# A change to a kernel

A Trainium2 kernel in raw Bass. Each change is traced through the code before it is run; then its result is given, and at the end why.

## The inputs

The reference program's inputs, by name, type and shape:

~~~text
x: float32 [32, 128, 128]
ctx_1024: float32 [32, 128, 128]
L0_attn_wq: float32 [16, 128, 8]
L0_attn_bq: float32 [16, 1, 8]
L0_attn_wk: float32 [16, 128, 8]
L0_attn_bk: float32 [16, 1, 8]
L0_attn_wv: float32 [16, 128, 8]
L0_attn_bv: float32 [16, 1, 8]
L0_attn_wo: float32 [128, 128]
L0_attn_bo: float32 [128]
L0_xattn_Wk: float32 [8, 8]
L0_xattn_Wq: float32 [8, 8]
L0_xattn_Wv: float32 [8, 8]
L0_xattn_Wo: float32 [128, 128]
L0_ffn_W1: float32 [512, 128]
L0_ffn_b1: float32 [512]
L0_ffn_W2: float32 [128, 512]
L0_ffn_b2: float32 [128]
~~~

## The kernel

This version passes the check below. Parts that the changes do not touch are left out, as marked.

~~~python
import struct
from contextlib import ExitStack
import concourse.bass as bass
from concourse import mybir
F32 = mybir.dt.float32
F16 = mybir.dt.float16
BF16 = mybir.dt.bfloat16
ALU = mybir.AluOpType
ACT = mybir.ActivationFunctionType
AXX = mybir.AxisListType.X
AX2 = mybir.AxisListType.XY
RMAX = bass.bass_isa.ReduceOp.max
B, S, D, H, E = 32, 128, 128, 16, 8
FF = 512
HALVES = 2
HH = H // HALVES
HQ = 4
PAIR = 2 * S
PAIRS = B // 2
# ... lines 20 to 23 left out
GROUPS_HALF = GROUPS // HALVES
GROUP_ROWS = 32
MAX_AT = GROUP_ROWS - 1
ROW_STEP = 4
MROW = 256.0
MROW_PAIR = struct.unpack("<f", struct.pack("<HH", 0x5C00, 0x5C00))[0]
Q_PARTS = (0, 0, 1)
K_PARTS = (0, 1, 0)
MAGIC = 12582912.0
NAMES = ("sq", "sk", "cq", "ck")
# ... lines 34 to 38 left out
RNG, TOP, SC, INV, ZR, ZU, ZP, LO, HI, OUT, ROUT, EOUT = range(12)
# ... lines 40 to 43 left out
LEAD_PAIRS = 5
ORDER = [("S", i) for i in range(LEAD_PAIRS)]
for _i in range(PAIRS - LEAD_PAIRS):
    ORDER += [("C", _i), ("S", LEAD_PAIRS + _i)]
ORDER += [("C", _i) for _i in range(PAIRS - LEAD_PAIRS, PAIRS)]
RING = 4
# ... lines 50 to 59 stand in the diff
class Task:
    def __init__(self, kind, m, pos):
        self.kind, self.m, self.pos = kind, m, pos
# ... lines 63 to 68 stand in the diff
    @property
    def k(self):
        return "sk" if self.kind == "S" else "ck"
SEQ = [Task(kind, 2 * i + half, 2 * at + half) for at, (kind, i) in enumerate(ORDER) for half in range(2)]
S_POS = {t.m: t.pos for t in SEQ if t.kind == "S"}
C_POS = {t.m: t.pos for t in SEQ if t.kind == "C"}
S_FIRST = {S_POS[2 * i]: i for i in range(PAIRS)}
# ... lines 76 to 85 stand in the diff
def decoder_layer(nc, xT, xN, cT, cN, wq, wk, wv, bq, bk, bv, woT_u, bo, Wk, Wq, Wv, woT_x,
                  w1T, b1, w2T, b2, out):
    with ExitStack() as ctx:
        def sb(name, shape, dt=F32):
            return ctx.enter_context(nc.sbuf_tensor(name, shape, dt))
        def sem(name):
            return ctx.enter_context(nc.semaphore(name))
        ident, ident_b = sb("ident", [128, 128]), sb("ident_b", [128, 128], BF16)
        head_mask = sb("head_mask", [128, H, E])
        wq_sb, wk_sb, wv_sb = sb("wq_sb", [128, D]), sb("wk_sb", [128, D]), sb("wv_sb", [128, D])
        wq_g, wk_g = sb("wq_g", [128, D]), sb("wk_g", [128, D])
        bqk_row, one_cell, bqk_sb = sb("bqk_row", [1, 2, D]), sb("one_cell", [1, 1]), sb("bqk_sb", [128, 2])
        bv_sb = sb("bv_sb", [128, 1])
        bv_wide = sb("bv_wide", [128, 128])
        wo_self, wo_cross, wo_raw = sb("wo_self", [128, D]), sb("wo_cross", [128, D]), sb("wo_raw", [128, D])
# ... lines 101 to 105 left out
        eps_col, magic_col = sb("eps_col", [128, 1]), sb("magic_col", [128, 1])
        minus_half = sb("minus_half", [128, 1])
        w1_sb, w2_sb = sb("w1_sb", [128, FF]), sb("w2_sb", [128, FF])
        w1_q, w2_q = sb("w1_q", [128, FF], BF16), sb("w2_q", [128, FF], BF16)
        w_abs, ones_2 = sb("w_abs", [128, 2]), sb("ones_2", [2, 128])
        w_top, w_top_diag = sb("w_top", [2, 1]), sb("w_top_diag", [2, 2])
# ... lines 112 to 115 left out
        xT_in = [sb(f"xT_in{i}", [128, PAIR]) for i in range(LOADS)]
# ... lines 117 to 119 left out
        x_bias = [sb(f"x_bias{i}", [128, 2, D]) for i in range(RING)]
        q_full, k_full, ck_full = sb("q_full", [128, PAIR]), sb("k_full", [128, PAIR]), sb("ck_full", [128, PAIR])
        cq_full = [sb(f"cq_full{i}", [128, PAIR]) for i in range(RING)]
        parts = {n: sb(f"parts_{n}", [128, 2, PAIR], F16) for n in NAMES}
# ... lines 124 to 126 left out
        stack = {n: [w.bitcast(F16).rearrange("r (a t) -> r a t", a=HQ) for w in stack_words[n]] for n in NAMES}
        x1_all = arena_q[:, 0:B * D].rearrange("p (b d) -> p b d", b=B)
        v_words = {"S": arena_q[:, B * D:2 * B * D], "C": arena_h[:, RING * 4 * words:RING * 4 * words + B * D]}
        v_tile = H * 32
        def v_aug(kind, ring, half):
            at = (2 * ring + half) * v_tile
            return v_words[kind][:, at:at + v_tile].rearrange("p (h c) -> p h c", h=H)
        def v_places(words_, i, first, count):
            return words_.rearrange("p (b i j c) -> p b i j c", i=2, j=4, c=32)[:, :, i, :, first:first + count]
        def v_pair(kind, ring):
            return v_words[kind][:, 2 * ring * v_tile:2 * (ring + 1) * v_tile]
# ... lines 138 to 150 stand in the diff
        hq = arena_q[:, :].bitcast(BF16).rearrange("p (c t) -> p c t", c=NHC)
        xqT = sb("xqT", [128, B * S], BF16)
        x_magic = [sb(f"x_magic{i}", [128, CH]) for i in range(2)]
        x_int = [sb(f"x_int{i}", [128, CH], BF16) for i in range(2)]
        ext = [sb(f"ext{i}", [128, 2]) for i in range(2)]
# ... lines 156 to 162 left out
        ps = ctx.enter_context(nc.psum_tensor("ps", [128, 8 * 512], F32))
        def bank(i, n=1):
# ... lines 165 to 167 left out
        ps_u = bank(4)
        ps_t = bank(5)
        ps_x = bank(6)
        ps_o = bank(7)
# ... lines 172 to 174 left out
        s_xT = [sem(f"xT_landed{i}") for i in range(LOADS)]
# ... lines 176 to 178 left out
        s_stack = {n: [sem(f"stack_{n}{i}_landed") for i in range(RING)] for n in NAMES}
        s_maxrow = [sem(f"max_row_landed{i}") for i in range(2)]
        s_out = [sem(f"out_stored{i}") for i in range(4)]
        b_turned, b_ready = sem("bq_bk_turned"), sem("bq_bk_ready")
        wg_ready, cleared, c_cleared = sem("group_weights_ready"), sem("self_stacks_cleared"), sem("cross_stacks_cleared")
        masks, columns, v_ready = sem("masks_ready"), sem("columns_ready"), sem("v_tiles_ready")
        mask_step, v_zeroed = sem("mask_step"), sem("v_zeroed")
        v0_zeroed, v0_ready = sem("first_v_zeroed"), sem("first_v_ready")
        blks, pe_setup, folded = sem("blocks_ready"), sem("setup_products_done"), sem("folded_weights_ready")
        w_ready, w_step, dve_step = sem("w_abs_ready"), sem("w_quant_step"), sem("dve_step")
        p1, p2, pv = sem("scores_done"), sem("shifted_done"), sem("pv_done")
        mt, tu, ta, oo, tx = (sem("max_turned"), sem("u_turned"), sem("att_turned"), sem("o_done"),
                              sem("x1_turned"))
        pqk, pvv, pck = sem("qk_projected"), sem("v_projected"), sem("ck_projected")
        mx, rs, an, yy, bs, ag = (sem("max_done"), sem("recip_done"), sem("att_done"), sem("y_done"),
                                  sem("stats_done"), sem("mean_var_done"))
        ve, rq, xn = sem("var_eps_done"), sem("rstd_done"), sem("x_new_done")
        ex, mte, ue, tae, txe = (sem("exp_done"), sem("max_rows_out"), sem("u_out"), sem("attT_out"),
                                 sem("cq_full_out"))
        eqk, evv, eck = sem("qk_full_out"), sem("v_out"), sem("ck_full_out")
        split_hi = {n: sem(f"split_hi_{n}") for n in NAMES}
        split_done = {n: sem(f"split_{n}") for n in NAMES}
        xb, vc, mm = sem("x_bias_done"), sem("v_ctx_done"), sem("min_max_done")
# ... lines 202 to 204 left out
        w_turned, w_diag, w_shared = sem("w_abs_turned"), sem("w_abs_diagonal"), sem("w_abs_shared")
# ... lines 206 to 219 left out
        def by_group(tile):
            return tile.rearrange("p (e g a) -> p g e a", g=GROUPS, a=HQ)
        def in_groups(tile):
            return tile.rearrange("p (g e a) -> p g e a", g=GROUPS, a=HQ)
        def need(eng, semaphore, count):
            if count > 0:
                eng.wait_ge(semaphore, count)
        def landed(i, ring, each=16):
            return (i // ring + 1) * each
# ... lines 229 to 236 left out
        def _(sp):
# ... lines 238 to 276 left out
            def ffn_loads():
                sp.dma_start(w1_sb[:, :], w1T).then_inc(w_ffn, 16)
# ... lines 279 to 282 left out
            def slot(k):
                nxt = task(k + 1)
                self_fill, cross_fill = S_FIRST.get(k + FILL_AT), C_FIRST.get(k + FILL_AT)
                if self_fill is not None:
                    if self_fill < RING:
                        sp.wait_ge(cleared, 1 if self_fill == 0 else 2)
# ... lines 289 to 292 left out
                if cross_fill is not None:
# ... lines 294 to 296 left out
                    fill("ck", K_PARTS, cross_fill)
                if nxt is not None:
                    sp.wait_ge(mte, nxt.pos + 1)
                    sp.dma_start(stack[nxt.q][nxt.ring][MAX_AT::GROUP_ROWS, :, nxt.half * S:nxt.half * S + S],
                                 max_rows[nxt.par][:, :]).then_inc(s_maxrow[nxt.par], 16)
                if self_fill is not None and self_fill > 0:
# ... lines 303 to 313 stand in the diff
            for g in range(NG):
                if g < NG - 1:
                    sp.wait_ge(f_za, g + 1)
                else:
                    sp.wait_ge(f_zd, 1)
# ... lines 319 to 322 left out
        def _(pool):
# ... lines 324 to 329 left out
            pool.memset(magic_col[:, :], MAGIC).then_inc(columns, 1)
# ... lines 331 to 335 left out
            pool.affine_select(out=head_mask[:, :, :], in_=head_mask[:, :, :], compare_op=ALU.is_ge, fill=0.0,
                               base=0, pattern=[[-E, H], [0, E]], channel_multiplier=1).then_inc(mask_step, 1)
# ... lines 338 to 340 left out
            def v_ones(words_):
                for i in range(2):
                    last = pool.memset(v_places(words_, i, 16 * i + E, E), 1.0)
                last.then_inc(v_ready, 1)
            rest = v_words["S"][:, 2 * v_tile:]
# ... lines 346 to 348 left out
            def blocks():
# ... lines 350 to 355 left out
                for b in range(2):
                    for i in range(2):
                        pool.tensor_tensor(places[:, b, i, :, :], small_w[:, 2, :].unsqueeze(1).broadcast_to([128, 4, E]),
                                           masked[:, b, i, :, :], ALU.mult)
                pool.wait_ge(w_out, 16 * 3)
                pool.tensor_tensor(bv_wide[:, :], bv_sb[:, 0:1].broadcast_to([128, 128]),
                                   zero_col[:, 0:1].broadcast_to([128, 128]), ALU.add).then_inc(blks, 1)
            def cross_ring(r):
                pool.memset(v_pair("C", r), 0.0).then_inc(v_zeroed, 1)
                pool.memset(stack_words["ck"][r], MROW_PAIR)
                pool.memset(stack_words["cq"][r], 0.0).then_inc(c_cleared, 1)
# ... lines 367 to 386 stand in the diff
                    if i == 0:
# ... lines 388 to 394 stand in the diff
                if i is not None:
                    pool.wait_ge(s_cN[i % LOADS], landed(i, LOADS))
                    if i >= RING:
                        pool.wait_ge(pv, 2 * C_POS[2 * (i - RING) + 1] + 2)
                    src = cN_in[i % LOADS][:, :, :].rearrange("p h (b i j e) -> p (h b) i j e", b=2, i=2, j=4)
                    for col in range(2):
                        dst = v_places(v_pair("C", i % RING), col, 16 * col, E)
                        last = pool.tensor_tensor(dst, src[:, :, col, :, :],
# ... lines 403 to 409 stand in the diff
                i = C_FIRST.get(k + CK_AT)
                if i is not None:
                    pool.wait_ge(eck, i + 1)
                    split(pool, "ck", ck_full[:, :], i)
# ... lines 414 to 418 left out
            def x2_bias(c):
                t = x2_all[:, c * 8:(c + 1) * 8, :]
                pool.tensor_tensor(t, t, b2_wide[:, :].unsqueeze(1).broadcast_to([128, 8, D]),
                                   ALU.add).then_inc(f_b, 1)
# ... lines 423 to 425 left out
            for g in range(NG):
# ... lines 427 to 431 left out
                pool.tensor_tensor(r[:, 0, :], mv[:, :, 1], qs[1][:, EOUT:EOUT + 1].broadcast_to([128, 4]), ALU.add).then_inc(f_ve, 1)
                pool.tensor_tensor(r[:, 3, :], mv[:, :, 0], minus_col[:, 0:1].broadcast_to([128, 4]), ALU.mult)
                pool.wait_ge(f_ve, g + 1)
                pool.tensor_tensor(r[:, 1, :], r[:, 0, :], minus_half[:, 0:1].broadcast_to([128, 4]), ALU.pow).then_inc(f_rx, 1)
                pool.wait_ge(f_rx, g + 1)
                pool.tensor_tensor(r[:, 2, :], r[:, 3, :], r[:, 1, :], ALU.mult).then_inc(f_sh, 1)
        @block.scalar
        def _(act):
# ... lines 440 to 481 stand in the diff
                    act.activation(probs[1][:, :], ps_s2, ACT.Exp, scale=SCALE).then_inc(ex, 1)
# ... lines 483 to 516 stand in the diff
                if c >= 2:
                    act.wait_ge(f_xi, c - 1)
                act.activation(x_magic[c % 2][:, :], x2_all[:, c * 8:(c + 1) * 8, :].rearrange("p b d -> p (b d)"),
                               ACT.Identity, bias=magic_col[:, :], scale=qs[0][:, INV:INV + 1]).then_inc(f_xm, 1)
            def xqT_out(c):
                act.wait_ge(f_xt, c + 1)
                act.copy(xqT[:, c * CH:(c + 1) * CH], bank(c % 2).bitcast(BF16)).then_inc(f_xo, 1)
# ... lines 524 to 528 left out
            for u in range(NU):
                c, hc = divmod(u, NHC)
                act.wait_ge(f_h, u + 1)
                act.activation(hT[:, hc, c * CH:(c + 1) * CH], bank(2 + 2 * (u % 3), 2), ACT.Gelu,
                               bias=b1_sb[:, hc:hc + 1], scale=qs[0][:, OUT:OUT + 1]).then_inc(f_g, 1)
# ... lines 534 to 559 left out
        def _(dve):
# ... lines 561 to 580 left out
            def folded_weights():
# ... lines 582 to 584 left out
                dve.tensor_copy(wo_cross[:, :], ps_t[:, 2 * D:3 * D]).then_inc(folded, 1)
            def weight_extremes():
                dve.wait_ge(w_ffn, 16 * 4)
                for j, w in enumerate((w1_sb, w2_sb)):
                    dve.tensor_reduce(w_abs[:, j:j + 1], w[:, :], AXX, ALU.max, apply_absolute_value=True).then_inc(w_ready, 1)
# ... lines 590 to 594 left out
            def weight_top():
                dve.wait_ge(w_turned, 1)
                own_step(dve.tensor_reduce(w_top[:, :], ps_t[0:2, 2 * S:3 * S], AXX, ALU.max))
                dve.tensor_scalar(w_top_diag[:, :], ident[0:2, 0:2], w_top[:, 0:1], None, ALU.mult).then_inc(w_diag, 1)
            def weight_scale():
                dve.wait_ge(w_shared, 1)
                own_step(dve.tensor_scalar(w_scale[:, :], ps_t[:, 3 * S:3 * S + 2], 1.0 / 127.0, 1e-8, ALU.mult, ALU.max))
            def weight_ints():
                for j, (w, q) in enumerate(((w1_sb, w1_q), (w2_sb, w2_q))):
                    dve.wait_ge(w_magic, j + 1)
                    dve.tensor_scalar(q[:, :], low_words(w[:, :]), -127.0, 127.0, ALU.max, ALU.min).then_inc(w_ints, 1)
            def x2_extremes(i):
                first, count = EXT_AT[i]
                rows = x2_all[:, first:first + count, :]
                dve.wait_ge(xn, C_POS[first + count - 1] + 1)
# ... lines 610 to 616 stand in the diff
                    dve.wait_ge(p1, 2 * b.pos + (half + 1))
                    if half == 0:
                        need(dve, mt, b.pos - 1)
                    dve.tensor_reduce(neg_max[b.par][:, HH * half:HH * half + HH],
                                      ps_s1.rearrange("p (h k) -> p h k", h=HH), AXX, ALU.max,
                                      negate=True).then_inc(mx, 1)
                if k == -5:
# ... lines 624 to 645 stand in the diff
                    weight_top()
                maximum(1)
                if k == 1:
                    weight_extremes()
# ... lines 650 to 669 stand in the diff
                    x2_extremes(i)
            over_slots(slot)
            step = [0]
            def own(ins):
# ... lines 674 to 676 left out
            def shared_extremes(i):
                dve.wait_ge(f_et, i + 1)
                own(dve.tensor_reduce(top[i][:, :], ps_ext[0:2, 0:128], AXX, ALU.max))
                dve.tensor_scalar(top_diag[i][:, :], ident[0:2, 0:2], top[i][:, 0:1], None, ALU.mult).then_inc(f_top, 1)
# ... lines 681 to 766 left out
            for b in range(4):
                last = dve.tensor_scalar(out_order(y_out[g % 4][:, b, :]),
                                         bank(g)[:, b * D:(b + 1) * D].rearrange("p (e h) -> p e h", h=H),
                                         o_mv[g % 4][:, b, 0:1], o_root[g % 4][:, 1, b:b + 1], ALU.subtract, ALU.mult)
            last.then_inc(f_zd, 1)
        @block.tensor
        def _(pe):
            pe.wait_ge(columns, 1)
            pe.wait_ge(w_b, 32)
            for j in range(2):
                last = pe.matmul(ps_t[:, j:j + 1], bqk_row[0:1, j, :], one_cell[0:1, 0:1], start=True, stop=True,
                                 skip_group_check=True)
            last.then_inc(b_turned, 1)
            def setup_products():
                pe.wait_ge(blks, 1)
                pe.wait_ge(b_ready, 1)
                pe.matmul(ps_t[:, 0:D], bv_wide[:, :], wo_self[:, :], start=True, stop=True, skip_group_check=True)
                pe.matmul(ps_t[:, D:2 * D], blk_k[:, :], blk_q[:, :].rearrange("p (g a e) -> p g e a", g=GROUPS, a=HQ),
                          start=True, stop=True, skip_group_check=True)
# ... lines 786 to 793 stand in the diff
                def scores(half):
                    s, s_half = (z, 1) if half == 0 else (a, 0)
                    if b is not None:
                        if half == 0 and b.half == 0:
                            for n in (b.q, b.k):
                                pe.wait_ge(s_stack[n][b.ring], landed(b.pair, RING, 16 * NTERM))
                        need(pe, mx, 2 * b.pos + half)
                    if s is not None:
                        if s_half == 0:
                            pe.wait_ge(s_maxrow[s.par], 16 * (s.pos // 2 + 1))
                        need(pe, ex, 2 * s.pos + s_half)
                    for j in range(HQ):
                        for g in range(GROUPS_HALF):
                            at = (HQ * g + j) * S
                            last = j == HQ - 1 and g == GROUPS_HALF - 1
                            if b is not None:
                                q, kk = operands(b)
# ... lines 811 to 815 left out
                            if s is not None:
                                q, kk = operands(s)
                                r = GROUP_ROWS * (GROUPS_HALF * s_half + g)
                                ins = pe.matmul(ps_s2[:, at:at + S], kk[r:r + GROUP_ROWS, j, :], q[r:r + GROUP_ROWS, j, :],
                                                start=True, stop=True, skip_group_check=True)
                                if last:
                                    ins.then_inc(p2, 1)
                def product(half):
                    if z is None:
# ... lines 825 to 831 stand in the diff
                            pe.wait_ge(vc, z.pair + 1)
# ... lines 833 to 856 stand in the diff
                        pe.wait_ge(eqk, 2 * vv + 2)
                        for half in range(2):
                            last = pe.matmul(ps_o[:, half * D:(half + 1) * D], xT_in[vv % LOADS][:, half * S:(half + 1) * S],
# ... lines 860 to 920 stand in the diff
                if c >= 2:
                    pe.wait_ge(f_xo, c - 1)
                for b in range(8):
                    last = pe.transpose(bank(c % 2).bitcast(BF16)[:, b * S:(b + 1) * S],
                                        x_int[c % 2][:, b * S:(b + 1) * S], ident_b[:, :])
                last.then_inc(f_xt, 1)
            def share_extremes(i):
                pe.wait_ge(f_ext, i + 1)
                pe.transpose(ps_ext[0:2, 0:128], ext[i][:, :], ident[:, :]).then_inc(f_et, 1)
                pe.wait_ge(f_top, i + 1)
                pe.matmul(ps_ext[:, 128:130], ones_2[:, :], top_diag[i][:, :], start=True, stop=True,
                          skip_group_check=True).then_inc(f_all, 1)
# ... lines 933 to 936 left out
            for u in range(NU):
# ... lines 938 to 941 left out
                for i in range(2):
                    last = pe.matmul(bank(2 + 2 * (u % 3) + i), w1_q[:, hc * 128:(hc + 1) * 128],
# ... lines 944 to 1009 left out
~~~

## The check

Each version is built for the chip and then run in the instruction-level simulator with its race detector on. The run must end, and the outputs must be finite and agree with the reference within bounds. A version can fail by a data race, a semaphore race, a deadlock, NaN or inf, wrong values, a read of memory that it has not written, or a refusal by the build. The simulator fills memory that was never written with NaN and refuses most reads of bytes that still belong to an earlier tile.

## Change 1, to the kernel above

~~~diff
--- before.py
+++ after.py
@@ -50,10 +50,9 @@
 LOADS = 2
 TASKS = 2 * B
 FIRST_SLOT, LAST_SLOT = -5, TASKS + 3
-QK_AT, V_AT, CK_AT, FILL_AT, VC_AT, BIAS_AT = 5, 4, 5, 4, 3, -1
-XT_AT, XN_AT, CT_AT, CN_AT = 7, 3, 8, 6
+Q_AT, K_AT, V_AT, CK_AT, FILL_AT, VC_AT, BIAS_AT = 6, 5, 4, 5, 4, 3, -1
+XT_AT, XT_LEAD_AT, XN_AT, CT_AT, CN_AT = 8, 7, 3, 8, 6
 CROSS_RING_AT = (1, 3, 5, 7)
-LEAD_SLOTS = 2
 EXT_AT = [(4 * i, 4) for i in range(B // 4 - 1)] + [(B - 4, 2), (B - 2, 2)]
 NEXT = len(EXT_AT)
 EXT_SLOTS = {TASKS - 2: (0, 1), TASKS - 1: (2, 3), TASKS: (4, 5), TASKS + 1: (6,), TASKS + 2: (7,)}
@@ -63,6 +62,8 @@
         self.pair, self.half = divmod(m, 2)
         self.ring = self.pair % RING
         self.par = pos % 2
+        self.at = pos // 2
+        self.lane = self.at % 2
     @property
     def q(self):
         return "sq" if self.kind == "S" else "cq"
@@ -76,10 +77,25 @@
 C_FIRST = {C_POS[2 * i]: i for i in range(PAIRS)}
 def task(k):
     return SEQ[k] if 0 <= k < TASKS else None
-def tasks_to(k):
-    return min(max(k + 1, 0), TASKS)
-def s_to(k):
-    return sum(p <= k for p in S_POS.values())
+def whole(k):
+    t = task(k)
+    return t if t is not None and t.half == 1 else None
+def pairs_to(k):
+    return min(max(k + 1, 0), TASKS) // 2
+def s_pairs_to(k):
+    return sum(S_POS[2 * i + 1] <= k for i in range(PAIRS))
+def q_pair(k):
+    i = S_FIRST.get(k + Q_AT)
+    if i is not None and i >= LEAD_PAIRS:
+        return i
+    i = S_FIRST.get(k + K_AT)
+    return i if i is not None and i < LEAD_PAIRS else None
+def k_pair(k):
+    return S_FIRST.get(k + K_AT)
+def v_pair_of(k):
+    return S_FIRST.get(k + V_AT)
+def ck_pair(k):
+    return C_FIRST.get(k + CK_AT)
 def over_slots(slot):
     for k in range(FIRST_SLOT, LAST_SLOT + 1):
         slot(k)
@@ -138,13 +154,13 @@
         neg_max = [sb(f"neg_max{i}", [128, H]) for i in range(2)]
         max_rows = [sb(f"max_rows{i}", [H, S], F16) for i in range(2)]
         probs = [sb(f"probs{i}", [128, HH * S]) for i in range(HALVES)]
-        u_sb = sb("u_sb", [128, 2 * S])
-        r_sum, att, attT = sb("r_sum", [128, H]), sb("att", [128, H, E]), sb("attT", [128, S])
-        y_sb = [sb(f"y_sb{i}", [128, D]) for i in range(2)]
-        stats = sb("stats", [128, 6])
-        mean_var = [sb(f"mean_var{i}", [128, 2]) for i in range(2)]
-        var_eps = [sb(f"var_eps{i}", [128, 1]) for i in range(2)]
-        rstd = [sb(f"rstd{i}", [128, 1]) for i in range(2)]
+        u_sb = sb("u_sb", [128, 4 * S])
+        r_sum, att, attT = sb("r_sum", [128, 2 * H]), sb("att", [128, 2 * H, E]), sb("attT", [128, PAIR])
+        y_sb = sb("y_sb", [128, 2, D])
+        stats = sb("stats", [128, 2, 6])
+        mean_var = [sb(f"mean_var{i}", [128, 2, 2]) for i in range(2)]
+        var_eps = [sb(f"var_eps{i}", [128, 2]) for i in range(2)]
+        rstd = [sb(f"rstd{i}", [128, 2]) for i in range(2)]
         x2_all = sb("x2_all", [128, B, D])
         x2_ext = sb("x2_ext", [128, 2, NEXT])
         hT = arena_h[:, :].rearrange("p (c t) -> p c t", c=NHC)
@@ -303,11 +319,13 @@
                     fill("sk", K_PARTS, self_fill)
                 if cross_fill is not None:
                     fill("cq", Q_PARTS, cross_fill)
-                for at, first, load in ((XT_AT, S_FIRST, load_xT), (XN_AT, S_FIRST, load_xN),
-                                        (CT_AT, C_FIRST, load_cT), (CN_AT, C_FIRST, load_cN)):
-                    i = first.get(k + at)
-                    if i is not None and not (load is load_xT and i < LOADS) and not (load is load_xN and i == 0):
-                        load(i)
+                for at, pairs, load in ((XT_LEAD_AT, range(LOADS, LEAD_PAIRS), load_xT),
+                                        (XT_AT, range(LEAD_PAIRS, PAIRS), load_xT), (XN_AT, range(1, PAIRS), load_xN)):
+                    if S_FIRST.get(k + at) in pairs:
+                        load(S_FIRST[k + at])
+                for at, load in ((CT_AT, load_cT), (CN_AT, load_cN)):
+                    if k + at in C_FIRST:
+                        load(C_FIRST[k + at])
                 if k == -2:
                     ffn_loads()
             over_slots(slot)
@@ -367,20 +385,22 @@
                 pool.wait_ge(v_zeroed, 2 + r)
                 v_ones(v_pair("C", r))
             def slot(k):
-                v = task(k - 4)
+                v = whole(k - 4)
                 if v is not None:
-                    pool.wait_ge(ag, v.pos + 1)
-                    pool.tensor_tensor(var_eps[v.par][:, :], mean_var[v.par][:, 1:2], eps_col[:, :], ALU.add).then_inc(ve, 1)
-                    pool.wait_ge(ve, v.pos + 1)
-                    need(pool, xn, v.pos - 1)
-                    pool.tensor_tensor(rstd[v.par][:, :], var_eps[v.par][:, :], minus_half[:, :], ALU.pow).then_inc(rq, 1)
+                    pool.wait_ge(ag, 2 * v.at + 2)
+                    pool.tensor_tensor(var_eps[v.lane][:, :], mean_var[v.lane][:, :, 1],
+                                       eps_col[:, 0:1].broadcast_to([128, 2]), ALU.add).then_inc(ve, 1)
+                    pool.wait_ge(ve, v.at + 1)
+                    need(pool, xn, 2 * (v.at - 1))
+                    pool.tensor_tensor(rstd[v.lane][:, :], var_eps[v.lane][:, :],
+                                       minus_half[:, 0:1].broadcast_to([128, 2]), ALU.pow).then_inc(rq, 1)
                 i = S_FIRST.get(k + FILL_AT)
                 if i:
                     pool.wait_ge(eqk, 2 * i + 2)
                     split(pool, "sk", k_full[:, :], i)
                 i = C_FIRST.get(k + FILL_AT)
                 if i is not None:
-                    pool.wait_ge(txe, 2 * i + 2)
+                    pool.wait_ge(txe, i + 1)
                     split(pool, "cq", cq_full[i % RING][:, :], i)
                 i = S_FIRST.get(k + BIAS_AT)
                 if i is not None:
@@ -388,7 +408,7 @@
                         pool.wait_ge(folded, 1)
                     pool.wait_ge(s_xN[i % RING], landed(i, RING))
                     if i >= RING:
-                        pool.wait_ge(yy, S_POS[2 * (i - RING) + 1] + 1)
+                        pool.wait_ge(yy, S_POS[2 * (i - RING)] // 2 + 1)
                     pool.tensor_tensor(x_bias[i % RING][:, :, :], xN_in[i % RING][:, :, :],
                                        bias_self[:, :].unsqueeze(1).broadcast_to([128, 2, D]), ALU.add).then_inc(xb, 1)
                 i = C_FIRST.get(k + VC_AT)
@@ -403,7 +423,7 @@
                                                   zero_col[:, 0:1].unsqueeze(2).unsqueeze(3).broadcast_to([128, 4, 4, E]),
                                                   ALU.add)
                     last.then_inc(vc, 1)
-                i = S_FIRST.get(k + QK_AT)
+                i = k_pair(k)
                 if i:
                     pool.wait_ge(eqk, 2 * i + 1)
                     split(pool, "sq", q_full[:, :], i)
@@ -440,42 +460,41 @@
             act.dma_start(wq_sb[:, :], wq).then_inc(w_q, 16)
             act.dma_start(wk_sb[:, :], wk).then_inc(w_k, 16)
             act.preload_act_table_set("natural_log_exp_and_others")
+            def q_out(i):
+                if i == 0:
+                    act.wait_ge(b_ready, 1)
+                act.wait_ge(pqk, 2 * i + 1)
+                need(act, split_done["sq"], i)
+                act.activation(q_full[:, :], ps_o[:, 0:PAIR], ACT.Identity, bias=bqk_sb[:, 0:1]).then_inc(eqk, 1)
+            def k_out(i):
+                act.wait_ge(pqk, 2 * i + 2)
+                need(act, split_done["sk"], i)
+                act.activation(k_full[:, :], ps_o[:, PAIR:2 * PAIR], ACT.Identity, bias=bqk_sb[:, 1:2]).then_inc(eqk, 1)
+            def v_out(i):
+                if i == 0:
+                    act.wait_ge(v0_ready, 2)
+                else:
+                    act.wait_ge(v_ready, 1)
+                act.wait_ge(pvv, i + 1)
+                if i >= RING:
+                    act.wait_ge(pv, 2 * S_POS[2 * (i - RING) + 1] + 2)
+                src = ps_o[:, 0:2 * D].rearrange("p (b i j e) -> p b i j e", b=4, i=2, j=4)
+                for col in range(2):
+                    last = act.copy(v_places(v_pair("S", i % RING), col, 16 * col, E), src[:, :, col, :, :])
+                last.then_inc(evv, 1)
+            def ck_out(i):
+                act.wait_ge(pck, i + 1)
+                need(act, split_done["ck"], i)
+                act.copy(ck_full[:, :], ps_o[:, 0:PAIR]).then_inc(eck, 1)
+            def first_sk():
+                act.wait_ge(split_done["sk"], 1)
+                act.wait_ge(cleared, 1)
+                for t, part in enumerate(K_PARTS):
+                    act.dma_start(stack["sk"][0][t::ROW_STEP, :, :],
+                                  parts["sk"][:, part, :]).then_inc(s_stack["sk"][0], 16)
             def slot(k):
-                a, z, w, v, nxt = task(k), task(k - 1), task(k - 2), task(k - 4), task(k + 1)
-                def evacuations():
-                    i = S_FIRST.get(k + QK_AT)
-                    if i is not None:
-                        if i == 0:
-                            act.wait_ge(b_ready, 1)
-                        act.wait_ge(pqk, i + 1)
-                        for j, (full, name) in enumerate(((q_full, "sq"), (k_full, "sk"))):
-                            need(act, split_done[name], i)
-                            act.activation(full[:, :], ps_o[:, j * PAIR:(j + 1) * PAIR], ACT.Identity,
-                                           bias=bqk_sb[:, j:j + 1]).then_inc(eqk, 1)
-                    i = S_FIRST.get(k + V_AT)
-                    if i is not None:
-                        if i == 0:
-                            act.wait_ge(v0_ready, 2)
-                        else:
-                            act.wait_ge(v_ready, 1)
-                        act.wait_ge(pvv, i + 1)
-                        if i >= RING:
-                            act.wait_ge(pv, 2 * S_POS[2 * (i - RING) + 1] + 2)
-                        src = ps_o[:, 0:2 * D].rearrange("p (b i j e) -> p b i j e", b=4, i=2, j=4)
-                        for col in range(2):
-                            last = act.copy(v_places(v_pair("S", i % RING), col, 16 * col, E), src[:, :, col, :, :])
-                        last.then_inc(evv, 1)
-                        if i == 0:
-                            act.wait_ge(split_done["sk"], 1)
-                            act.wait_ge(cleared, 1)
-                            for t, part in enumerate(K_PARTS):
-                                act.dma_start(stack["sk"][0][t::ROW_STEP, :, :],
-                                              parts["sk"][:, part, :]).then_inc(s_stack["sk"][0], 16)
-                    i = C_FIRST.get(k + CK_AT)
-                    if i is not None:
-                        act.wait_ge(pck, i + 1)
-                        need(act, split_done["ck"], i)
-                        act.copy(ck_full[:, :], ps_o[:, 0:PAIR]).then_inc(eck, 1)
+                a, z, nxt = task(k), task(k - 1), task(k + 1)
+                zz, w, v = whole(k - 1), whole(k - 2), whole(k - 5)
                 if z is not None:
                     act.wait_ge(p2, 2 * z.pos + 2)
                     need(act, pv, 2 * z.pos)
@@ -483,34 +502,40 @@
                 if nxt is not None:
                     act.wait_ge(mt, nxt.pos + 1)
                     need(act, s_maxrow[nxt.par], 16 * (nxt.pos // 2))
-                    act.mul(max_rows[nxt.par][:, :], ps_x[0:H, S:2 * S], 1.0 / MROW).then_inc(mte, 1)
-                if k >= LEAD_SLOTS:
-                    evacuations()
+                    act.mul(max_rows[nxt.par][:, :], ps_x[0:H, PAIR:PAIR + S], 1.0 / MROW).then_inc(mte, 1)
+                if q_pair(k - 1) is not None and q_pair(k - 1) >= LEAD_PAIRS:
+                    q_out(q_pair(k - 1))
+                if v_pair_of(k - 1) is not None:
+                    v_out(v_pair_of(k - 1))
                 if a is not None:
                     act.wait_ge(p2, 2 * a.pos + 1)
                     need(act, pv, 2 * a.pos - 1)
                     act.activation(probs[0][:, :], ps_s2, ACT.Exp, scale=SCALE).then_inc(ex, 1)
-                if k < LEAD_SLOTS:
-                    evacuations()
-                if z is not None:
-                    act.wait_ge(pv, 2 * z.pos + 2)
-                    need(act, tu, z.pos)
-                    act.copy(u_sb[:, :], ps_u[:, 0:2 * S]).then_inc(ue, 1)
+                if v is not None and v.kind == "S":
+                    act.wait_ge(tx, v.pair + 1)
+                    need(act, split_done["cq"], v.pair - RING + 1)
+                    act.copy(cq_full[v.ring][:, :], ps_x[:, 0:PAIR]).then_inc(txe, 1)
+                if zz is not None:
+                    act.wait_ge(pv, 2 * zz.pos + 2)
+                    need(act, tu, zz.at)
+                    act.copy(u_sb[:, :], ps_u).then_inc(ue, 1)
                 if w is not None:
-                    act.wait_ge(ta, w.pos + 1)
-                    if v is not None and v.kind == "S":
-                        act.wait_ge(tx, v.m + 1)
-                    need(act, oo, w.pos)
-                    act.copy(attT[:, :], ps_x[:, 0:S]).then_inc(tae, 1)
+                    act.wait_ge(ta, w.at + 1)
+                    need(act, oo, w.at)
+                    act.copy(attT[:, :], ps_x[:, 0:PAIR]).then_inc(tae, 1)
+                if q_pair(k) is not None and q_pair(k) < LEAD_PAIRS:
+                    q_out(q_pair(k))
+                if k_pair(k) is not None:
+                    k_out(k_pair(k))
+                if ck_pair(k) is not None:
+                    ck_out(ck_pair(k))
+                if k == FIRST_SLOT:
+                    first_sk()
                 if k == 3:
                     act.wait_ge(w_step, 3)
-                    for j, w in enumerate((w1_sb, w2_sb)):
-                        act.activation(w[:, :], w[:, :], ACT.Identity, bias=magic_col[:, :],
+                    for j, w_ in enumerate((w1_sb, w2_sb)):
+                        act.activation(w_[:, :], w_[:, :], ACT.Identity, bias=magic_col[:, :],
                                        scale=w_inv[:, j:j + 1]).then_inc(w_magic, 1)
-                if v is not None and v.kind == "S":
-                    act.wait_ge(tx, v.m + 1)
-                    need(act, split_done["cq"], v.pair - RING + 1)
-                    act.copy(cq_full[v.ring][:, v.half * S:v.half * S + S], ps_x[:, 2 * S:3 * S]).then_inc(txe, 1)
             over_slots(slot)
             act.preload_act_table(ACT.Gelu)
             def x_to_magic(c):
@@ -610,7 +635,8 @@
                 dve.tensor_reduce(x2_ext[:, 0, i:i + 1], rows, AX2, ALU.max).then_inc(mm, 1)
                 dve.tensor_reduce(x2_ext[:, 1, i:i + 1], rows, AX2, ALU.min, negate=True).then_inc(mm, 1)
             def slot(k):
-                b, w, x, v = task(k + 2), task(k - 2), task(k - 3), task(k - 4)
+                b = task(k + 2)
+                w, x, v = whole(k - 2), whole(k - 3), whole(k - 4)
                 def maximum(half):
                     if b is None:
                         return
@@ -624,22 +650,30 @@
                     pair_0()
                 maximum(0)
                 if w is not None:
-                    u = ps_t[:, 0:2 * S].rearrange("p (h c) -> p h c", c=16)
-                    dve.wait_ge(tu, w.pos + 1)
+                    u = ps_t.rearrange("p (h c) -> p h c", c=16)
+                    dve.wait_ge(tu, w.at + 1)
                     dve.reciprocal(r_sum[:, :], u[:, :, E]).then_inc(rs, 1)
                 if v is not None:
-                    dve.wait_ge(rq, v.pos + 1)
-                    if v.kind == "S":
-                        dst, src = in_groups(x1_all[:, v.m, :]), by_group(y_sb[v.par][:, :])
+                    for i in range(2):
+                        dve.wait_ge(bs, 2 * v.at + i + 1)
+                        dve.bn_aggr(mean_var[v.lane][:, i, :], stats[:, i, :]).then_inc(ag, 1)
+                if w is not None:
+                    dve.wait_ge(rs, w.at + 1)
+                    need(dve, ta, w.at)
+                    dve.tensor_tensor(att[:, :, :], u[:, :, 0:E], r_sum[:, :].unsqueeze(2).broadcast_to([128, 2 * H, E]),
+                                      ALU.mult).then_inc(an, 1)
+                if x is not None:
+                    dve.wait_ge(oo, x.at + 1)
+                    if x.kind == "S":
+                        dve.wait_ge(xb, x.pair + 1)
+                        dve.tensor_tensor(y_sb[:, :, :], ps_o[:, 0:2 * D].rearrange("p (t d) -> p t d", t=2),
+                                          x_bias[x.ring][:, :, :], ALU.add).then_inc(yy, 1)
                     else:
-                        dst, src = x2_all[:, v.m, :], y_sb[v.par][:, :]
-                    dve.tensor_scalar(dst, src, mean_var[v.par][:, 0:1], rstd[v.par][:, :],
-                                      ALU.subtract, ALU.mult).then_inc(xn, 1)
-                if w is not None:
-                    dve.wait_ge(rs, w.pos + 1)
-                    need(dve, ta, w.pos)
-                    dve.tensor_tensor(att[:, :, :], u[:, :, 0:E], r_sum[:, :].unsqueeze(2).broadcast_to([128, H, E]),
-                                      ALU.mult).then_inc(an, 1)
+                        dve.wait_ge(xn, S_POS[x.m] + 1)
+                        for i in range(2):
+                            last = dve.tensor_tensor(by_group(y_sb[:, i, :]), by_group(ps_o[:, i * D:(i + 1) * D]),
+                                                     in_groups(x1_all[:, x.m - 1 + i, :]), ALU.add)
+                        last.then_inc(yy, 1)
                 if k == 1:
                     folded_weights()
                 if k == 2:
@@ -650,20 +684,19 @@
                 if k == 2:
                     weight_scale()
                     own_step(dve.reciprocal(w_inv[:, :], w_scale[:, :]))
+                if v is not None:
+                    dve.wait_ge(rq, v.at + 1)
+                    for i in range(2):
+                        if v.kind == "S":
+                            dst, src = in_groups(x1_all[:, v.m - 1 + i, :]), by_group(y_sb[:, i, :])
+                        else:
+                            dst, src = x2_all[:, v.m - 1 + i, :], y_sb[:, i, :]
+                        dve.tensor_scalar(dst, src, mean_var[v.lane][:, i, 0:1], rstd[v.lane][:, i:i + 1],
+                                          ALU.subtract, ALU.mult).then_inc(xn, 1)
                 if x is not None:
-                    dve.wait_ge(oo, x.pos + 1)
-                    if x.kind == "S":
-                        dve.wait_ge(xb, x.pair + 1)
-                        dst, own, residual = y_sb[x.par][:, :], ps_o[:, 0:D], x_bias[x.ring][:, x.half, :]
-                    else:
-                        dve.wait_ge(xn, S_POS[x.m] + 1)
-                        dst, own, residual = (by_group(y_sb[x.par][:, :]), by_group(ps_o[:, 0:D]),
-                                              in_groups(x1_all[:, x.m, :]))
-                    dve.tensor_tensor(dst, own, residual, ALU.add).then_inc(yy, 1)
-                    dve.wait_ge(yy, x.pos + 1)
-                    dve.bn_stats(stats[:, :], y_sb[x.par][:, :]).then_inc(bs, 1)
-                    dve.wait_ge(bs, x.pos + 1)
-                    dve.bn_aggr(mean_var[x.par][:, :], stats[:, :]).then_inc(ag, 1)
+                    dve.wait_ge(yy, x.at + 1)
+                    for i in range(2):
+                        dve.bn_stats(stats[:, i, :], y_sb[:, i, :]).then_inc(bs, 1)
                 if k == 4:
                     weight_ints()
                 for i in EXT_SLOTS.get(k, ()):
@@ -786,8 +819,8 @@
                 pe.matmul(ps_t[:, 2 * D:3 * D], blk_v[:, :], wo_raw[:, :], start=True, stop=True,
                           skip_group_check=True).then_inc(pe_setup, 1)
             def slot(k):
-                b, a, z, w, x, v, nxt = (task(k + 2), task(k), task(k - 1), task(k - 2), task(k - 3), task(k - 4),
-                                         task(k + 1))
+                b, a, z, nxt = task(k + 2), task(k), task(k - 1), task(k + 1)
+                w, x, v = whole(k - 2), whole(k - 3), whole(k - 5)
                 def operands(t):
                     tok = slice(t.half * S, t.half * S + S)
                     return stack[t.q][t.ring][:, :, tok], stack[t.k][t.ring][:, :, tok]
@@ -825,7 +858,7 @@
                         return
                     pe.wait_ge(ex, 2 * z.pos + half + 1)
                     if half == 0:
-                        need(pe, ue, z.pos)
+                        need(pe, ue, z.at)
                         if z.kind == "S":
                             pe.wait_ge(evv, z.pair + 1)
                         else:
@@ -833,24 +866,30 @@
                     heads_of = v_aug(z.kind, z.ring, z.half)
                     for g in range(GROUPS_HALF):
                         for j in range(HQ):
-                            last = pe.matmul(ps_u[32 * j:32 * j + 32, half * S:(half + 1) * S],
+                            at = (2 * z.half + half) * S
+                            last = pe.matmul(ps_u[32 * j:32 * j + 32, at:at + S],
                                              heads_of[:, HQ * (GROUPS_HALF * half + g) + j, :],
                                              probs[half][:, (HQ * g + j) * S:(HQ * g + j + 1) * S],
                                              start=(g == 0), stop=(g == GROUPS_HALF - 1), skip_group_check=True)
                     last.then_inc(pv, 1)
                 def projections():
-                    qk, vv, ck = S_FIRST.get(k + QK_AT), S_FIRST.get(k + V_AT), C_FIRST.get(k + CK_AT)
-                    if qk is not None or vv is not None or ck is not None:
-                        need(pe, yy, tasks_to(k - 4))
-                    if qk is not None:
-                        if qk == 0:
+                    qq, kk, vv, ck = q_pair(k), k_pair(k), v_pair_of(k), ck_pair(k)
+                    if not qq is kk is vv is ck is None:
+                        need(pe, yy, pairs_to(k - 3))
+                    if qq is not None:
+                        if qq == 0:
                             pe.wait_ge(wg_ready, 2)
-                        pe.wait_ge(s_xT[qk % LOADS], landed(qk, LOADS))
-                        need(pe, evv, qk)
-                        for j, w_g in enumerate((wq_g, wk_g)):
-                            last = pe.matmul(ps_o[:, j * PAIR:(j + 1) * PAIR], w_g[:, :], xT_in[qk % LOADS][:, :], start=True,
-                                             stop=True, skip_group_check=True)
-                        last.then_inc(pqk, 1)
+                        pe.wait_ge(s_xT[qq % LOADS], landed(qq, LOADS))
+                        need(pe, evv, qq)
+                        if qq >= LEAD_PAIRS:
+                            pe.wait_ge(eck, qq - LEAD_PAIRS + 1)
+                        pe.matmul(ps_o[:, 0:PAIR], wq_g[:, :], xT_in[qq % LOADS][:, :], start=True, stop=True,
+                                  skip_group_check=True).then_inc(pqk, 1)
+                    if kk is not None:
+                        if kk >= LEAD_PAIRS:
+                            pe.wait_ge(eqk, 2 * kk + 1)
+                        pe.matmul(ps_o[:, PAIR:2 * PAIR], wk_g[:, :], xT_in[kk % LOADS][:, :], start=True, stop=True,
+                                  skip_group_check=True).then_inc(pqk, 1)
                     if vv is not None:
                         if vv == 0:
                             pe.wait_ge(w_v, 16)
@@ -860,61 +899,70 @@
                                              wv_sb[:, :], start=True, stop=True, skip_group_check=True)
                         last.then_inc(pvv, 1)
                     if ck is not None:
+                        need(pe, evv, min(LEAD_PAIRS + ck, PAIRS))
+                        need(pe, eck, ck)
                         pe.wait_ge(s_cT[ck % LOADS], landed(ck, LOADS))
                         pe.wait_ge(folded, 1)
                         pe.matmul(ps_o[:, 0:PAIR], g_cross[:, :], cT_in[ck % LOADS][:, :], start=True, stop=True,
                                   skip_group_check=True).then_inc(pck, 1)
                 scores(0)
                 product(0)
+                if x is not None:
+                    pe.wait_ge(tae, x.at + 1)
+                    need(pe, yy, x.at)
+                    if k_pair(k - 1) is not None:
+                        pe.wait_ge(eqk, 2 * k_pair(k - 1) + 2)
+                    if ck_pair(k - 1) is not None:
+                        pe.wait_ge(eck, ck_pair(k - 1) + 1)
+                    for i in range(2):
+                        last = pe.matmul(ps_o[:, i * D:(i + 1) * D], attT[:, i * S:(i + 1) * S],
+                                         (wo_self if x.kind == "S" else wo_cross)[:, :], start=True, stop=True,
+                                         skip_group_check=True)
+                    last.then_inc(oo, 1)
                 if nxt is not None:
                     pe.wait_ge(masks, 1)
                     pe.wait_ge(mx, 2 * nxt.pos + 2)
                     need(pe, mte, nxt.pos)
-                    need(pe, tae, tasks_to(k - 3))
-                    need(pe, txe, s_to(k - 5))
-                    pe.transpose(ps_x[0:H, S:2 * S], neg_max[nxt.par][:, :], ident[:, :]).then_inc(mt, 1)
+                    need(pe, tae, pairs_to(k - 3))
+                    need(pe, txe, s_pairs_to(k - 6))
+                    pe.transpose(ps_x[0:H, PAIR:PAIR + S], neg_max[nxt.par][:, :], ident[:, :]).then_inc(mt, 1)
                 if w is not None:
-                    pe.wait_ge(ue, w.pos + 1)
-                    need(pe, an, w.pos)
-                    if w.pos == 0:
-                        pe.wait_ge(folded, 1)
-                        pe.wait_ge(w_ready, 2)
-                        pe.transpose(ps_t[0:2, 2 * S:3 * S], w_abs[:, :], ident[:, :]).then_inc(w_turned, 1)
-                    if w.pos == 1:
+                    pe.wait_ge(ue, w.at + 1)
+                    need(pe, an, w.at)
+                    if w.at == 0:
                         pe.wait_ge(w_step, 2)
-                    for blk in range(2):
+                    for blk in range(4):
                         last = pe.transpose(ps_t[:, blk * S:(blk + 1) * S], u_sb[:, blk * S:(blk + 1) * S], ident[:, :])
                     last.then_inc(tu, 1)
-                if k >= LEAD_SLOTS:
-                    projections()
+                if k == 2:
+                    pe.wait_ge(folded, 1)
+                    pe.wait_ge(w_ready, 2)
+                    pe.transpose(ps_t[0:2, 2 * S:3 * S], w_abs[:, :], ident[:, :]).then_inc(w_turned, 1)
                 scores(1)
+                if v is not None and v.kind == "S":
+                    pe.wait_ge(xn, v.pos + 1)
+                    need(pe, tae, pairs_to(k - 3))
+                    need(pe, mte, min(max(k + 2, 0), TASKS))
+                    for i in range(2):
+                        last = pe.transpose(ps_x[:, i * S:(i + 1) * S], x1_all[:, v.m - 1 + i, :], ident[:, :])
+                    last.then_inc(tx, 1)
                 product(1)
-                if k < LEAD_SLOTS:
-                    projections()
+                if w is not None:
+                    pe.wait_ge(an, w.at + 1)
+                    need(pe, mte, min(max(k + 2, 0), TASKS))
+                    need(pe, tae, w.at)
+                    need(pe, txe, s_pairs_to(k - 6))
+                    for i in range(2):
+                        last = pe.transpose(ps_x[:, i * S:(i + 1) * S],
+                                            att[:, i * H:(i + 1) * H, :].rearrange("p h e -> p (h e)"), ident[:, :])
+                    last.then_inc(ta, 1)
+                projections()
                 if k == 0:
                     setup_products()
-                if x is not None:
-                    pe.wait_ge(tae, x.pos + 1)
-                    need(pe, yy, x.pos)
-                    for first, at, n, each in ((S_FIRST, QK_AT, eqk, 2), (S_FIRST, V_AT, evv, 1), (C_FIRST, CK_AT, eck, 1)):
-                        i = first.get(k + at)
-                        if i is not None:
-                            pe.wait_ge(n, each * (i + 1))
-                    pe.matmul(ps_o[:, 0:D], attT[:, :], (wo_self if x.kind == "S" else wo_cross)[:, :],
-                              start=True, stop=True, skip_group_check=True).then_inc(oo, 1)
-                if w is not None:
-                    pe.wait_ge(an, w.pos + 1)
-                    need(pe, mte, tasks_to(k + 1))
-                    need(pe, tae, tasks_to(k - 3))
-                    need(pe, txe, s_to(k - 5))
-                    pe.transpose(ps_x[:, 0:S], att[:, :, :].rearrange("p h e -> p (h e)"), ident[:, :]).then_inc(ta, 1)
-                    if w.pos == 0:
-                        pe.wait_ge(w_diag, 1)
-                        pe.matmul(ps_t[:, 3 * S:3 * S + 2], ones_2[:, :], w_top_diag[:, :], start=True, stop=True,
-                                  skip_group_check=True).then_inc(w_shared, 1)
-                if v is not None and v.kind == "S":
-                    pe.wait_ge(xn, v.pos + 1)
-                    pe.transpose(ps_x[:, 2 * S:3 * S], x1_all[:, v.m, :], ident[:, :]).then_inc(tx, 1)
+                if k == 2:
+                    pe.wait_ge(w_diag, 1)
+                    pe.matmul(ps_t[:, 3 * S:3 * S + 2], ones_2[:, :], w_top_diag[:, :], start=True, stop=True,
+                              skip_group_check=True).then_inc(w_shared, 1)
             over_slots(slot)
             def turn_x(c):
                 pe.wait_ge(f_xi, c + 1)
~~~

### Trace

1. Hunks in order.
- Constants: `QK_AT` splits into `Q_AT`=6 and `K_AT`=5, plus `XT_LEAD_AT`; `LEAD_SLOTS` is gone.
- Task: `at` (pair position) and `lane`.
- Helpers: `whole`, `pairs_to`, `s_pairs_to`, `q_pair`, `k_pair`, `v_pair_of`, `ck_pair`.
- Buffers: `u_sb`, `r_sum`, `att`, `attT`, `stats`, `mean_var`, `var_eps`, `rstd` hold two tasks; `y_sb` becomes one pair tile.
- SP: load slots.
- Pool: `ve`, `rq` per pair; counts on `ag`, `xn`, `txe`, `yy`.
- ACT: q and k evacuated separately; new order; `ue`, `tae`, `txe` per pair.
- DVE: pair work; `bs`, `ag`, `xn` twice per pair.
- PE: `ps_u` uses 512 columns, `ps_t` four blocks, `ps_x` 0:256 for att or x1 and 256:384 for the maximum, `ps_o` 0:256 for o, q, v, ck and 256:512 for k. `pqk` now rises twice per pair.

2. Slots. S pairs start at 0,2,4,6,8,12,16,...,52; C pairs at 10,14,...,50,54,56,58,60,62. Hence q runs at -5,-3,-1,1,3, then 6,10,...,46; k at -5,-3,-1,1,3,7,11,...,47; v at -4,-2,0,2,4,8,...,48; ck at 5,9,...,45,49,51,53,55,57. A pair ending at odd position p has `ue` at p+1, `tu`/`an`/`ta`/`tae` at p+2, `oo`/`yy`/`bs` at p+3, `ag`/`rq`/`xn` at p+4, `tx`/`txe` at p+5.

3. `ps_u`. Does the first half of a new pair overwrite unread columns? `need(pe, ue, z.at)`: for pos 2, at=1, so `ue`>=1, and ACT gives that after `pv` >= 4. Each 32-partition quadrant has its own group: start at g=0, then g=1, with no other start between. Columns (2*half_task+half)*128 end at 512. Sound.

4. `ps_t`. Slot 3 is the first `w`. PE waits `w_step` 2, which follows DVE's read of columns 384:386. The slot 2 transpose waits `folded`, so DVE's read of the setup products is over. DVE's `weight_top` needs only `w_turned`, issued before `scores(1)`; `w_shared` comes at the end of PE's slot 2, after DVE's second maximum is served. No cycle. Later pairs wait `an` >= w.at.

5. DVE pair data. `yy` at p+3 overwrites `y_sb`, last read by the `xn` instructions at the preceding slot, on the same in-order engine. `bn_stats` waits `yy`; `bn_aggr` waits `bs` 2*at+1 and 2*at+2; Pool waits `ag` 2*at+2. `rstd` lane reuse needs the reads of pair at-2: `need(pool, xn, 2 * (v.at - 1))`, exactly that count. `mean_var` reuse is covered because DVE waited the older `rq`. The residual wait `S_POS[x.m] + 1` has odd position, so it equals 2*at+2. Batch 31 gets `xn` at slot 67, the last slot.

6. `ps_x`, one bank. `mt` in slot k waits `tae` for positions through k-3 and `txe` for positions through k-6, matching all earlier `ta` and `tx`. `tx` at even k and `ta` at odd k wait `mte` k+2, produced early in ACT's slot k. First trip: `ta` slot 3, `tae` slot 3, `oo` slot 4; `tx` slot 6 after `xn` >= 2. No mutual wait: ACT's slot-3 `tae` follows exp of `a`, which needs only `scores(1)`; `ta` follows that in PE order.

7. `ps_o` in the steady state. Slot 6 q5: `yy` >= pairs_to(3)=2, given by that slot's x; `evv` 5; `eck` 1. Slot 7 k5: `pe.wait_ge(eqk, 2 * kk + 1)` = 11, so ACT has left the bank after q. Slot 8: x waits `eqk` 12; v5 waits `eqk` 12 and `yy` 3. Slot 9: ck1 waits `evv` 6. Slot 10: x waits `eck` 2. At the tail, q15 in slot 46 needs `eck` 11 from slot 45; k15 in 47 needs `eqk` 31; v15 in 48; ck11 in 49 needs `evv` 16. All close.

8. `ps_o` in the lead. Slot -5 has both qq=0 and kk=0. PE issues `pe.matmul(ps_o[:, 0:PAIR], ...).then_inc(pqk, 1)`, then, because the guard is `if kk >= LEAD_PAIRS`, no wait before `pe.matmul(ps_o[:, PAIR:2 * PAIR], ...)`. ACT's `q_out(0)` needs `act.wait_ge(pqk, 2 * i + 1)` = 1, met by the first matmul alone, then reads `ps_o[:, 0:PAIR]`. Both regions lie in bank(7): 512 fp32 columns, 2 KiB, all partitions. Could another line order them?

9. `b_ready` concerns the bias columns, not the k matmul. `need(act, split_done["sq"], 0)` is no wait. PE does not wait for `eqk` 1 before k. The old code incremented `pqk` only on the second matmul, so ACT read both halves after PE had stopped writing the bank; the split removed that edge. The same holds for pairs 1 to 4: ACT waits 3, 5, 7, 9 while the k matmul produces 4, 6, 8, 10. The Trainium skill's PSUM page says TensorE writing and ScalarE reading the same bank and quadrant at once collide even at disjoint columns, with a hardware error and wrong reads. The columns are disjoint, yet a PSUM bank conflict remains, at the very first projection.

10. Is the overlap merely theoretical? The q increment fires on completion, and the k matmul is next in PE's queue with 256 moving columns, so ACT's read begins while it writes. The steady state guards this same pair with `eqk`, as do `ps_x` waits for disjoint columns; the lead alone lacks it.

11. Remaining places. Pool's `txe` i+1 for C0 in slot 6 is met by ACT's slot 6. `x_bias` reuse waits `S_POS[...] // 2 + 1`, the right pair count. `first_sk` waits the first k split, which follows `k_out`. The waits inside `load_xT` are left out and give no finding. New operands are fp32 tiles on legal engines; PSUM is read by DVE and ACT only.

12. Ranking: steps 8 to 10 give an unordered PE write and ACT read of bank 7 in slot -5, before any other phase. No cycle or wrong count was found elsewhere. The forecast is a data race of the PSUM bank kind; the residual doubt is whether disjoint columns of one bank are reported.

Verdict before the run: it fails with a data race (chance of passing: 22 in 100).

### Result

The version failed with a data race.

~~~text
PsumBankConflict: PSUM bank conflict (core 0): Activation READ(ps) and the earlier PE WRITE(ps) both use PSUM bank 7, partitions 0-31, and nothing orders them: the earlier instruction is PE instruction #4 and engine Activation is only synchronized with PE instructions through #3.
Prior Instruction I-3725 :  PE Matmult out=[dt.float32@ps_set+3840:[[4096, 128], [1, 256]]] in=[dt.float32@xT_in0_set:[[256, 128], [1, 256]], dt.float32@wk_g_set:[[128, 128], [1, 128]]] start_tensor_calc=True stop_tensor_calc=True tile_size=(128, 128) tile_position=(0, 0)  update:S[qk_projected]++1
Current Instruction I-1317 : ACT Activation wait:S[qk_projected]>=1 out=[dt.float32@q_full_set:[[256, 128], [1, 256]]] in=[dt.float32@ps_set+3584:[[4096, 128], [1, 256]], dt.float32@bqk_sb_set:[[2, 128], [1, 1]], 1, 0] func=ActivationFunctionType.Identity  update:S[qk_full_out]++1
~~~

## Trying a fix

Steps 8 and 9 found it. PE instruction #4 is the `wk_g` product into bank 7 (`ps+3840`); Activation I-1317 waits for `qk_projected` 1, so it is synchronized only through #3, the q product. `q_out` must wait for both products of pairs 0 to 4.

~~~diff
--- before.py
+++ after.py
@@ -464,5 +464,5 @@
                 if i == 0:
                     act.wait_ge(b_ready, 1)
-                act.wait_ge(pqk, 2 * i + 1)
+                act.wait_ge(pqk, 2 * i + (2 if i < LEAD_PAIRS else 1))
                 need(act, split_done["sq"], i)
                 act.activation(q_full[:, :], ps_o[:, 0:PAIR], ACT.Identity, bias=bqk_sb[:, 0:1]).then_inc(eqk, 1)
~~~

For a lead pair PE issues q and k back to back, so count 2 * i + 2 needs nothing from ACT and closes no cycle; the next product in the bank waits for `eqk` or `evv`. From pair 5 on the count stays 2 * i + 1, since k there waits for q's evacuation. The risk is a second fault hidden by the early stop, perhaps resting on the left-out load waits; the printed counts for the other banks come out consistent. Chance of passing: 83 in 100.

The patched version failed with a data race.

~~~text
RaceCondition: Single-core race (core 0)
WRITE(y_sb) without proper synchronization with prior op READ(y_sb) which is DVE instruction #52, but this WRITE is only synchronized with DVE instructions through #51.
Prior Instruction I-2553 : DVE TensorScalarPtr wait:S[rstd_done]>=1 out=[dt.float32@arena_q_set:[[8192, 128], [1, 128]]] in=[dt.float32@y_sb_set:[[256, 128], [4, 4], [16, 8], [1, 4]], dt.float32@mean_var0_set:[[4, 128], [1, 1]], dt.float32@rstd0_set:[[2, 128], [1, 1]]] op0=AluOpType.subtract reverse0=False op1=AluOpType.mult reverse1=False apply_transpose=False is_tensor_scalar_addr=False is_scalar_tensor_tensor=False is_tensor_tensor_scan=False negate_second_output=False  update:S[x_new_done]++1
[cut]
~~~

### A second try, on top of the first

The PSUM conflict no longer shows; a fault that it hid does. DVE #52 is I-2553, the first normalisation of pair 0: it reads `y_sb` from offset 0 in slot 4. In slot 5 the residual addition of pair 1 writes that tile, having waited for nothing that follows #52. The change merged the two alternating `y_sb` tiles into one and moved the addition ahead of `bn_stats`; queue order on DVE, on which step 5 relied, does not count as synchronization. Pair x.at needs both `xn` increments of every earlier pair, a count of 2 * x.at. A wait before the branch covers self and cross pairs. `stats` is covered by the `rq` wait, which follows `ag`; `mean_var` by the `bs` wait, `r_sum` and `att` through `tu` and `ta`.

~~~diff
--- before.py
+++ after.py
@@ -665,4 +665,5 @@
                 if x is not None:
                     dve.wait_ge(oo, x.at + 1)
+                    need(dve, xn, 2 * x.at)
                     if x.kind == "S":
                         dve.wait_ge(xb, x.pair + 1)
~~~

Pair x.at - 1 ends at least two slots earlier, so its two `xn` increments stand in an earlier DVE slot and the total before this addition is exactly 2 * x.at. The wait cannot block on later DVE work, and no later increment can overtake it. It orders both the self and the cross additions behind the old reads. Another hidden fault in left-out lines, such as the load waits or the feed-forward start, remains the risk. Chance of passing: 80 in 100.

The patched version passed the check.

The run confirms both waits together; the wait on `xn` was not tested without the first one, and the patched version was not run on a chip. The cure gives up ACT's q read during the lead k product.

The second cause says "in slot 4" and "in slot 5". By `whole(k - 4)` and `whole(k - 3)` these are slots 5 and 6. It also says the change "moved the addition ahead of `bn_stats`"; it stood there before.

## Why change 1 failed

Bank 7: the rule, stated by the Trainium skill's PSUM page and enforced by the checker, goes by bank and quadrant, so disjoint columns do not help. The kernel before the change incremented `pqk` only after both products. By that page an overlap on a chip raises an error and can return wrong data; that the two overlap in time there is likely, not run.

`y_sb`: the race detector does not take DVE queue order as protection for a tile that is overwritten after a read. It asks for a wait that reaches that read. Before the change two tiles alternated by `par`. Between the `xn` read of a tile and its next write stood the other task's `dve.wait_ge(bs, x.pos + 1)`, on an increment that came after that read. With one tile the next addition is the very next one, and for pair 1 none of the waits between (`p1`, `mt`, `oo`, `xb`) is on an increment that follows that read. The message is cut before the writing instruction; that it is pair 1's addition follows from the code, in which only the additions write `y_sb`. `need(dve, xn, 2 * x.at)` supplies such a wait for self and cross pairs. Whether a chip would let this write reach the tile before the read is done is not shown; the runs show only that the check asks for the wait.

The trace in hindsight. Steps 8 to 10 decided the first fault. Recounted, the lead waits 1, 3, 5, 7, 9 are each one short of the k product's 2, 4, 6, 8, 10.

Step 12's doubt about disjoint columns is settled: the checker reports them. Its finding of no other fault did not hold. Step 5 closed the single `y_sb` on DVE order, which the second run refused; the single tile with an added wait passes in the patched version. For `mean_var`, the older `rq` wait reaches Pool's reads, and DVE's own reads in the normalisation are reached by the `bs` wait as well.

Step 10's actual overlap in time is not measured; the message shows only missing order. Step 4's `w_step` count rests on the left-out `own_step` helper, and step 11's first k split on the left-out `pair_0`.

To carry over. When one semaphore increment covering two matmuls into one PSUM bank is split in two, check that a reader of the first half still waits for the second write, or that the second write waits for the reader, in the lead-in branch as well as the steady one. When two alternating tiles become one, check again that between the last compute read and the next write stands a wait on the increment of that read, of a later compute instruction of its engine, or of an instruction issued after a wait for one of these, or, on one engine, an explicit drain, since the check asks for such order even on one engine.
